# A change to a kernel

A Trainium2 kernel in raw Bass. Each change is traced through the code before it is run; then its result is given, and at the end why.

## The inputs

From the reference program:

~~~python
kernel_name = 'mk_decoder_preln_d1_seqx_r4_a7e439'
~~~

The reference program's inputs, by name, type and shape:

~~~text
x: float32 [4, 512, 512]
itok_BxS_13_99985: int32 [4, 512]
ctx_2048: float32 [4, 512, 512]
L0_attn_Wqk: float32 [512, 512]
L0_attn_bqk: float32 [512]
L0_attn_Wv: float32 [512, 512]
L0_attn_bv: float32 [512]
L0_attn_Wu: float32 [512, 512]
L0_attn_bu: float32 [512]
L0_attn_Wo: float32 [512, 512]
L0_attn_bo: float32 [512]
L0_attn_ln_g: float32 [512]
L0_attn_ln_b: float32 [512]
L0_ffn_W_up: float32 [2048, 512]
L0_ffn_W_gate: float32 [2048, 512]
L0_ffn_W_down: float32 [512, 2048]
~~~

## The kernel

This version passes the check below. Parts that the changes do not touch are left out, as marked.

~~~python
from contextlib import ExitStack
import numpy as np
import concourse.bass as bass
from concourse import mybir
ALU = mybir.AluOpType
ACT = mybir.ActivationFunctionType
AX = mybir.AxisListType
F32 = mybir.dt.float32
F16 = mybir.dt.float16
BF16 = mybir.dt.bfloat16
I32 = mybir.dt.int32
P = 128
B, S, D = 4, 512, 512
FF = 2048
K = D // P
T = S // P
NT = B * T
HD = 32
E = 4
VOCAB = 25000
STEPS = NT + E - 1
C = FF // P
CTX_SCALE = 256.0
HID_SCALE = 8.0
# ... lines 25 to 30 stand in the diff
        return es.enter_context(nc.sbuf_tensor(name, shape, dt))
    def sem(name):
        return es.enter_context(nc.semaphore(name))
    x_v = x.rearrange("b (t p) d -> p (b t) d", p=P)
    tok_v = itok.rearrange("b (t p) -> p (b t)", p=P)
# ... lines 36 to 42 left out
    xs_dram = nc.dram_tensor("sorted_tokens", (NT * P, D), F32, kind="Internal").ap()
    x1_dram = nc.dram_tensor("sorted_residual", (NT * P, D + 1), F32, kind="Internal").ap()
    xs_v = xs_dram.rearrange("(c p) d -> p c d", p=P)
    x1_v = x1_dram.rearrange("(c p) d -> p c d", p=P)
    rows = sb("rows", [P, NT, D + 1])
    w_att = sb("w_att", [P, 4, 2, K, D], F16)
    w_moe = sb("w_moe", [P, E, 2, K, D], F16)
    region = sb("region", [P, 6, T, D])
    stage = sb("stage", [P, 2, T, D])
    nrm = sb("nrm", [P, T, D])
    n2 = sb("n2", [P, T, D])
    tmp = sb("tmp", [P, 2, D])
    tmpA = sb("tmpA", [P, 2, D])
    late = sb("late", [P, 2, FF])
# ... lines 57 to 64 left out
    st = [sb(f"st{i}", [P, T, 6]) for i in range(3)]
    mv = [sb(f"mv{i}", [P, T, 2]) for i in range(3)]
# ... lines 67 to 70 left out
    qs = sb("qs", [P, 3])
    thr = sb("thr", [P, 2, 3])
    hk = sb("hk", [P, 2])
    tok = sb("tok", [P, NT], I32)
    tokf = sb("tokf", [P, NT])
    last = sb("last", [P, E])
# ... lines 77 to 81 left out
    starts_i = sb("starts_i", [P, STEPS], I32)
    own = sb("own", [P, STEPS])
    step_expert = sb("step_expert", [1, STEPS], I32)
    step_tile = sb("step_tile", [1, STEPS], I32)
    step_off = sb("step_off", [1, STEPS], I32)
    resid = rows[:, :, 0:D]
    row_id = rows[:, :, :].bitcast(I32)[:, :, D:D + 1]
    xT = late[:, 0].bitcast(F16).rearrange("p (i k s) -> p i k s", i=2, k=K)
    a32 = late[:, 1, 0:2 * D].rearrange("p (i d) -> p i d", i=2)
    kvm = late[:, 1, 2 * D:3 * D].rearrange("p (k e) -> p k e", k=K)
    head_mask = late[:, 1, 3 * D:4 * D].rearrange("p (k e) -> p k e", k=K)
    rt = region[:, 5, 0, 0:(3 * E + 1 + E) * NT].rearrange("p (e c) -> p e c", c=NT)
    ge, member, before = rt[:, 0:E + 1], rt[:, E + 1:2 * E + 1], rt[:, 2 * E + 1:3 * E + 1]
    scan = region[:, 5, 1, 0:2 * E * NT].rearrange("p (i e c) -> p i e c", i=2, e=E)
    qT, kk, vv, uT, on = [region[:, i] for i in range(5)]
    aT = region[:, 5].rearrange("p a b -> p (a b)").bitcast(F16).rearrange("p (h k s) -> p h k s", h=2, k=K)
    tern = [region[:, 2 * i:2 * i + 2].rearrange("p a b c -> p (a b c)").bitcast(BF16)
            .rearrange("p (c n) -> p c n", c=C) for i in range(3)]
    signs = late[:, :, :].bitcast(BF16).rearrange("p q (s r d) -> p q s r d", s=2, r=T)
# ... lines 101 to 120 stand in the diff
        ident_made pool_const started scatter_out starts_made bias_added rs1_first rs1 rs_o rs_o_last rs2 rs2_last rs3
        w_hi w_lo ctx_mm ctx_hi ctx_lo abs_done abs_mm scale_step
        route_step route_pos steps_made route_mm route_read route_ready
        x_stat x_aggr x_norm t1_mm x_hi x_lo
# ... lines 125 to 132 stand in the diff
            eng.lower_val(value)
        eng.wait_ge(s["started"], 1)
        eng.wait_ge(s[name], value)
    block = es.enter_context(nc.Block())
    @block.sync
    def _(sp):
        for t in range(T):
            sp.dma_start(resid[:, t], x_v[:, t]).then_inc(s[f"x_first{t}"], 16)
        sp.dma_start(att_slot[0], att_v[0]).then_inc(s["att_in0"], 16)
        for i, v in enumerate((bqk, bu, ln_g, ln_b)):
            sp.dma_start(cols[:, i], column(v), allow_slow_non_contiguous=True).then_inc(s["cols_in"], 16)
        sp.dma_start(tok[:, :], tok_v, allow_slow_non_contiguous=True).then_inc(s["tok_in"], 16)
        for m in (1, 2, 3):
            sp.dma_start(att_slot[m], att_v[m]).then_inc(s[f"att_in{m}"], 16)
        sp.dma_start(bv_bc[:, :], bv.partition_broadcast(P)).then_inc(s["rows_in"], 16)
        sp.dma_start(bo_bc[:, :], bo.partition_broadcast(P)).then_inc(s["rows_in"], 16)
        sp.dma_start(resid[:, T:NT], x_v[:, T:NT]).then_inc(s["x_rest"], 16)
        def expert_weights(b):
            sp.dma_start(stage[:, 0], ctx_v[:, bass.ds(b, 1)].rearrange("p a r d -> p (a r) d")).then_inc(
                s["stage_in0"], 16)
        def summed_unit(b, j, slot):
            sp.dma_start(stage[:, slot], unit_v[j][:, bass.ds(b, 1)].rearrange("p a r d -> p (a r) d")).then_inc(
                s[f"stage_in{slot}"], 16)
        def weights(b, first):
            if first:
                sp.wait_ge(s["w_lo"], 1)
                expert_weights(b)
                sp.wait_ge(s["w_lo"], 2)
                summed_unit(b, 0, 1)
            else:
                sp.wait_ge(s["abs_done"], 3 * b - 1)
                expert_weights(b)
                sp.wait_ge(s["abs_done"], 3 * b)
                summed_unit(b, 0, 1)
            sp.wait_ge(s["ctx_mm"], 4 * b + 4)
            summed_unit(b, 1, 0)
            sp.wait_ge(s["abs_done"], 3 * b + 1)
# ... lines 170 to 173 left out
        def unit(g, j):
            sp.dma_start(unit_slot[j], unit_v[j][:, bass.ds(g, 1)].rearrange("p a r d -> p (a r) d")).then_inc(
                s[f"unit_in{j}"], 16)
        def sorted_tile(i):
            sp.dma_start(xs_slot[i % 3], xs_v[:, i]).then_inc(s[f"xs_in{i % 3}"], 16)
        def sorted_residual(b):
            sp.dma_start(rows[:, T * b:T * b + T], x1_v[:, T * b:T * b + T]).then_inc(s[f"x1_in{b}"], 16)
        sp.wait_ge(s["abs_done"], 3 * B - 1)
        unit(0, 0)
        sp.wait_ge(s["abs_done"], 3 * B)
        unit(0, 1)
        sp.wait_ge(s["t1_mm"], T * B)
        unit(0, 2)
        sp.wait_ge(s["scattered"], 16 * NT)
        for i in range(3):
            sorted_tile(i)
        sp.wait_ge(s["sign_b"], 1)
        unit(1, 0)
        sp.wait_ge(s["x1_sent"], 16 * NT)
        sorted_residual(0)
        sp.wait_ge(s["sign_b"], 2)
        unit(1, 1)
        sp.wait_ge(s["sign_b"], 3)
        unit(1, 2)
        for n in range(6):
            sp.wait_ge(s["tx_mm"], n + 1)
            sorted_tile(n + 3)
            if n % 2 == 0:
                sorted_residual(1 + n // 2)
            sp.wait_ge(s["sign_b"], n + 4)
            unit(2 + n // 3, n % 3)
# ... lines 205 to 218 stand in the diff
    def _(pool):
        pool.memset(ones[:, :], 1.0).then_inc(s["pool_const"], 1)
        pool.memset(halfs[:, :], -0.5).then_inc(s["pool_const"], 1)
        pool.wait_ge(s["pool_const"], 2)
# ... lines 223 to 227 left out
        def late_constants():
# ... lines 229 to 237 left out
            pool.iota(starts_i[:, :], pattern=[[P, STEPS]], base=0, channel_multiplier=0).then_inc(s["starts_made"], 1)
            pool.iota(lane_i[:, :], pattern=[[0, 1]], base=0, channel_multiplier=1).then_inc(s["starts_made"], 1)
            pool.iota(row_id.rearrange("p n o -> p (n o)"), pattern=[[P, NT]], base=0, channel_multiplier=1).then_inc(s["starts_made"], 1)
        def rsqrt(i, aggr, wait, tiles, done, k):
            wait_apart(pool, aggr, wait)
            pool.tensor_scalar(ve[i][:, tiles], mv[i][:, tiles, 1], LN_EPS, 0.0, ALU.add, ALU.add).then_inc(s[done], 1)
            pool.wait_ge(s[done], 2 * k + 1)
            pool.tensor_tensor(rs[i][:, tiles], ve[i][:, tiles], halfs[:, tiles], ALU.pow).then_inc(s[done], 1)
# ... lines 246 to 249 left out
        def scatter(b, t):
            pool.wait_ge(s["x2_norm"], T * b + t + 1)
            pool.indirect_dma_start(xs_dram, row_of(T * b + t), n2[:, t], None).then_inc(s["scattered"], 16)
# ... lines 253 to 255 left out
        def batch(b):
            pool.wait_ge(s["x_norm"], T * b + T)
            pool.wait_ge(s["v_bias"], T * b + 1)
            for t in range(T):
                pool.tensor_tensor(resid[:, T * b + t], resid[:, T * b + t], bo_bc[:, :], ALU.add).then_inc(s["bias_added"], 1)
# ... lines 261 to 278 left out
        def step_tables():
# ... lines 280 to 282 left out
            part = [sv[:, i] for i in range(6, 9)]
# ... lines 284 to 300 left out
            count_of(t4, tile, [float(S * m) for m in range(1, B)])
            made_by(pool.tensor_scalar(t4, t4, float(2 * K * S - S), 0.0, ALU.mult, ALU.add))
            made_by(pool.tensor_tensor(t4, t4, tile, ALU.add))
            made_by(pool.tensor_scalar(row, tile, 1.0 / P, 0.0, ALU.mult, ALU.add))
# ... lines 305 to 316 left out
        rsqrt_tile(2, "x2_aggr", T * (B - 1), 0, "rs2_last")
        for t in range(1, T):
            rsqrt_tile(2, "x2_aggr", T * (B - 1), t, "rs2_last")
            scatter(B - 1, t - 1)
# ... lines 321 to 341 stand in the diff
        def first_norm(b1, tiles=range(T)):
            for t in tiles:
                act.wait_ge(s["t1_mm"], T * b1 + t + 1)
                act.activation(xT[:, 0, :, t * P:(t + 1) * P], tr[t % 2].rearrange("p (k s) -> p k s", k=K),
                               ACT.Copy).then_inc(s["x_hi"], 1)
        def split(m):
            act.wait_ge(s[f"att_in{m}"], 16)
            act.activation(w_att[:, m, 0], att_slot[m], ACT.Copy).then_inc(s["w_hi"], 1)
        def ctx_hi(b, k):
            act.wait_ge(s["ctx_mm"], 4 * b + k + 1)
            act.activation(w_moe[:, bass.ds(b, 1), 0, k].rearrange("p a d -> p (a d)"), prep[:, :], ACT.Copy,
                           scale=CTX_SCALE).then_inc(s["ctx_hi"], 1)
        def affine(b, k):
# ... lines 355 to 357 left out
            act.activation(tmpA[:, k % 2], tr[k % 2][:, :], ACT.Identity, bias=cols[:, 3, k:k + 1],
                           scale=cols[:, 2, k:k + 1]).then_inc(s["n_aff"], 1)
        def gated_hi(b, k):
            act.wait_ge(s["a_mul"], K * b + k + 1)
            act.activation(aT[:, 0, k], a32[:, k % 2], ACT.Copy).then_inc(s["a_hi"], 1)
        def v_act(b, t):
            act.wait_ge(s["v_bias"], T * b + t + 1)
            act.activation(vv[:, t], vv[:, t], ACT.Silu).then_inc(s["v_act"], 1)
        def magnitudes(b, j):
            slot, n = ((1, 1), (0, 2), (1, 2))[j]
            act.wait_ge(s[f"stage_in{slot}"], 32 * b + 16 * n)
            act.activation(stage[:, slot], stage[:, slot], ACT.Abs,
                           accum_out=absacc[:, j, bass.ds(b, 1)]).then_inc(s["abs_done"], 1)
        def batch(b, first, last):
            for m in range(K):
# ... lines 373 to 375 left out
                act.activation(tmp[:, m % 2], acc[m % 2][:, :], ACT.Exp, bias=cols[:, 0, m:m + 1]).then_inc(s["q_exp"], 1)
# ... lines 377 to 398 left out
            for t in range(T):
                act.wait_ge(s["tk_mm"], T * b + t + 1)
                act.activation(kk[:, t], tr[t % 2][:, :], ACT.Copy).then_inc(s["k_copy"], 1)
# ... lines 402 to 424 left out
        def u_act(b, m):
            act.wait_ge(s["u_mm"], K * b + m + 1)
            act.activation(uT[:, m], acc[m % 2][:, :], ACT.Silu, bias=cols[:, 1, m:m + 1]).then_inc(s["u_act"], 1)
        def o_copies(b):
            act.wait_ge(s["tn_mm"], K * b)
            for t in range(T):
                act.wait_ge(s["o_mm"], T * b + t + 1)
                act.activation(on[:, t], o_ps[t % 2][:, :], ACT.Copy).then_inc(s["o_copy"], 1)
        def unit_copies(g, j):
            for r in range(T):
                act.wait_ge(s["unit_mm"], T * (3 * g + j) + r + 1)
                if j < 2:
                    dst, src = tern[j][:, bass.ds(T * g + r, 1)].rearrange("p a n -> p (a n)"), q_ps[r][:, :]
                else:
                    dst, src = tern[j][:, T * r:T * r + T, bass.ds(P * g, P)], q_ps[r].rearrange("p (c d) -> p c d", c=T)
                act.activation(dst, src, ACT.Copy).then_inc(s["unit_copy"], 1)
# ... lines 441 to 466 left out
        gated_hi(B - 1, 3)
        unit_copies(0, 0)
        unit_copies(0, 1)
        def xs_hi(i):
# ... lines 471 to 480 stand in the diff
            act.activation(sil, z_ps[:, :], ACT.Silu, scale=1.0 / CTX_SCALE).then_inc(s["z_act"], 1)
            if i + 1 < NT:
                xs_hi(i + 1)
            if i == 0:
                unit_copies(0, 2)
            elif i < 10:
                unit_copies(1 + (i - 1) // 3, (i - 1) % 3)
# ... lines 488 to 523 stand in the diff
            dve.bn_stats(st[i][:, t], src).then_inc(s[stat], 1)
        def aggregate(i, t, stat, n, aggr):
            wait_apart(dve, stat, n)
            dve.bn_aggr(mv[i][:, t], st[i][:, t]).then_inc(s[aggr], 1)
        def normalise(i, dst, src, t, done):
            dve.tensor_scalar(dst, src, mv[i][:, t, 0:1], rs[i][:, t:t + 1], ALU.subtract, ALU.mult).then_inc(s[done], 1)
        def x_tile(n):
            return resid[:, bass.ds(n, 1)].rearrange("p a d -> p (a d)")
        def first_stats(b1):
            for t in range(T):
                tile_stats(0, t, x_tile(T * b1 + t), "x_stat")
            for t in range(T):
                aggregate(0, t, "x_stat", T * b1 + T, "x_aggr")
        def first_norm(b1):
            dve.wait_ge(s["rs1"], 2 * b1)
            dve.wait_ge(s["t1_mm"], T * b1)
            for t in range(T):
                normalise(0, nrm[:, t], x_tile(T * b1 + t), t, "x_norm")
        def first_norm_lo(b1, tiles):
            for t in tiles:
                dve.wait_ge(s["x_hi"], T * b1 + t + 1)
                cut = slice(t * P, (t + 1) * P)
                dve.tensor_tensor(xT[:, 1, :, cut], tr[t % 2].rearrange("p (k s) -> p k s", k=K),
                                  xT[:, 0, :, cut], ALU.subtract).then_inc(s["x_lo"], 1)
        def split(m):
            dve.wait_ge(s["w_hi"], m + 1)
            dve.tensor_tensor(w_att[:, m, 1], att_slot[m], w_att[:, m, 0], ALU.subtract).then_inc(s["w_lo"], 1)
# ... lines 551 to 565 left out
        def routing_starts():
            dve.wait_ge(s["route_mm"], 2)
            route(dve.tensor_copy(scan[:, 0], kv_ps[:, 0:E * NT].rearrange("p (e c) -> p e c", e=E)))
            dve.tensor_tensor(before[:, :, :], kv_ps[:, E * NT:2 * E * NT].rearrange("p (e c) -> p e c", e=E),
                              scan[:, 0], ALU.subtract).then_inc(s["route_read"], 1)
# ... lines 571 to 610 left out
        def gated_mul(b, k, last=False):
# ... lines 612 to 646 left out
        def ctx_lo(b, k):
            dve.wait_ge(s["ctx_hi"], 4 * b + k + 1)
            hi = w_moe[:, bass.ds(b, 1), 0, k].rearrange("p a d -> p (a d)")
            lo = w_moe[:, bass.ds(b, 1), 1, k].rearrange("p a d -> p (a d)")
# ... lines 651 to 739 left out
        def signs_of(g, j):
# ... lines 741 to 744 left out
            else:
                dve.wait_ge(s["u_mm" if q == 0 else "o_mm"], NT)
            dve.tensor_scalar(signs[:, q % 2, 0], unit_slot[j], thr[:, 0, j:j + 1], None, ALU.is_gt).then_inc(s["sign_a"], 1)
            dve.tensor_scalar(signs[:, q % 2, 1], unit_slot[j], thr[:, 1, j:j + 1], -1.0, ALU.is_lt,
                              ALU.mult).then_inc(s["sign_b"], 1)
# ... lines 750 to 761 left out
        dve.tensor_reduce(abssum[:, :], absacc[:, :, :], AX.X, ALU.add).then_inc(s["scale_step"], 1)
# ... lines 763 to 771 left out
        dve.tensor_scalar(qs[:, :], prep[:, 0:3], 1.0 / (FF * D), Q_EPS, ALU.mult, ALU.add).then_inc(s["scale_step"], 1)
        dve.wait_ge(s["scale_step"], 2)
        dve.tensor_scalar(thr[:, 0], qs[:, :], 0.5, None, ALU.mult).then_inc(s["scale_step"], 1)
        dve.tensor_scalar(thr[:, 1], qs[:, :], -0.5, None, ALU.mult).then_inc(s["scale_step"], 1)
        dve.tensor_tensor(hk[:, 1:2], qs[:, 0:1], qs[:, 1:2], ALU.mult).then_inc(s["scale_step"], 1)
        dve.wait_ge(s["scale_step"], 5)
        dve.tensor_scalar(hk[:, 1:2], hk[:, 1:2], qs[:, 2:3], HID_SCALE, ALU.mult, ALU.mult).then_inc(s["scale_step"], 1)
        dve.reciprocal(hk[:, 0:1], qs[:, 0:1]).then_inc(s["scale_step"], 1)
        dve.wait_ge(s["scale_step"], 7)
        dve.tensor_scalar(hk[:, 0:1], hk[:, 0:1], 1.0 / HID_SCALE, None, ALU.mult).then_inc(s["scale_step"], 1)
# ... lines 782 to 793 left out
        def xs_lo(i):
            dve.wait_ge(s["xs_hi"], i + 1)
            hi, lo = (x3T[:, i // T, h, :, (i % T) * P:(i % T + 1) * P] for h in range(2))
            dve.tensor_tensor(lo, tx_ps.rearrange("p (k s) -> p k s", k=K), hi, ALU.subtract).then_inc(s["xs_lo"], 1)
        def y_add(i):
            tile = dve.value_load(step_tile[0:1, i:i + 1], min_val=0, max_val=NT - 1)
            dve.wait_ge(s["y_mm"], i + 1)
            dve.wait_ge(s["y_evac"], i)
            if i < NT and i % T == 0:
# ... lines 803 to 819 stand in the diff
            elif i < 10:
                signs_of(1 + (i - 1) // 3, (i - 1) % 3)
            dve.wait_ge(s["z_act"], i + 1)
            dve.wait_ge(s["h_hi"], i)
# ... lines 824 to 887 stand in the diff
            for i in range(4):
                mm = pe.transpose(dst[:, i * P:(i + 1) * P], src(i), ident[:, :])
            return mm
        def partial(dst, lhs, rhs, pairs, chunks, start, stop):
            steps = [(i, j, k) for k in chunks for i, j in pairs]
            for n, step in enumerate(steps):
                mm = pe.matmul(dst, lhs(*step), rhs(*step), start=(start and n == 0), stop=(stop and n == len(steps) - 1))
            return mm
        ones_b = ones[:, :].bitcast(BF16)
        def keep_busy(bank, n):
            for i in range(n):
                pe.matmul(bank[:, 0:P], ones_b[:, 0:P], ones_b[:, P:2 * P], start=True, stop=True)
        def product(dst, lhs, rhs):
            return partial(dst, lhs, rhs, PARTS, range(K), True, True)
        def first_norm(b1, tiles):
            for t in tiles:
# ... lines 904 to 906 left out
                elif not (isinstance(b1, int) and b1 == 0):
                    pe.wait_ge(s["k_copy"], T * b1 - 1 + t)
                transposes(tr[t % 2], lambda k: nrm[:, t, k * P:(k + 1) * P]).then_inc(s["t1_mm"], 1)
        def ctx_part(b, k):
            pe.wait_ge(s["ctx_lo"], 4 * b + k)
            transposes(prep, lambda r: stage[:, 0, r, k * P:(k + 1) * P]).then_inc(s["ctx_mm"], 1)
# ... lines 913 to 923 left out
        def project(b, bank_free):
# ... lines 925 to 927 left out
            for t in range(T):
# ... lines 929 to 936 left out
                dst = acc[t % 2][:, :]
                lhs, rhs = lambda i, j, k: aT[:, i, k, cut], lambda i, j, k: w_att[:, 3, j, k]
                if bank_free is None and t == 0:
                    for k in range(K):
                        pe.wait_ge(s["a_lo"], K * b + k + 1)
                        mm = partial(dst, lhs, rhs, PARTS, [k], k == 0, k == K - 1)
                    mm.then_inc(s["wo_mm"], 1)
                else:
                    product(dst, lhs, rhs).then_inc(s["wo_mm"], 1)
# ... lines 946 to 955 left out
        def batch(b, first, last):
            if not first:
                pe.wait_ge(s["x_lo"], T * b + T)
            for m in range(K):
# ... lines 960 to 964 left out
                dst = acc[m % 2][:, :]
# ... lines 966 to 1029 left out
            for m in range(K):
                cut = slice(m * P, (m + 1) * P)
                for t in range(T):
                    mm = pe.matmul(kv_ps[:, cut], kk[:, t, cut], vv[:, t, cut], start=(t == 0), stop=(t == T - 1))
# ... lines 1034 to 1037 left out
            for t in range(T):
# ... lines 1039 to 1043 left out
                for k in range(K):
                    cut = slice(k * P, (k + 1) * P)
                    mm = pe.matmul(o_ps[t % 2][:, cut], qT[:, k, t * P:(t + 1) * P], kvm[:, k], start=True, stop=True)
# ... lines 1047 to 1054 left out
        def unit_transposes(g, j):
            u = 3 * g + j
            pe.wait_ge(s["sign_b"], u + 1)
            for r in range(T):
                if u > 0:
                    pe.wait_ge(s["unit_copy"], T * (u - 1) + r + 1)
                for q in range(T):
                    cut = slice(q * P, (q + 1) * P)
                    for h in range(2):
                        mm = pe.matmul(q_ps[r][:, cut], signs[:, u % 2, h, r, cut], ident_b[:, :],
                                         start=(h == 0), stop=(h == 1))
                mm.then_inc(s["unit_mm"], 1)
# ... lines 1067 to 1086 left out
        pe.wait_ge(s["o_copy"], NT)
# ... lines 1088 to 1097 left out
        def first(i):
            w = weights_of(i)
            off = pe.value_load(step_off[0:1, i:i + 1], min_val=0, max_val=(B - 1) * 2 * K * S + S - P)
            pe.wait_ge(s["xs_lo"], min(i, NT - 1) + 1)
            pe.wait_ge(s["h_mul"], i)
            product(z_ps[:, :], lambda i, j, k: sorted_T[:, bass.ds(off + (i * K + k) * S, P)], w).then_inc(s["z_mm"], 1)
        def second(i):
            w = weights_of(i)
            pe.wait_ge(s["h_lo"], i + 1)
            pe.wait_ge(s["y_evac"], i)
            product(y_ps[:, :], lambda i, j, k: hT[:, i, k * P:(k + 1) * P], w).then_inc(s["y_mm"], 1)
        def expert_step(i):
            first(i)
            if i + 1 < NT:
                xs_transpose(i + 1)
            if i > 0:
                second(i - 1)
            if i == 0:
                unit_transposes(0, 2)
            elif i < 10:
                unit_transposes(1 + (i - 1) // 3, (i - 1) % 3)
            pe.wait_ge(s["h_mul"], i + 1)
            pe.wait_ge(s["h_lo"], i)
            transposes(th_ps, lambda k: h32[:, k * P:(k + 1) * P]).then_inc(s["th_mm"], 1)
        pe.wait_ge(s["route_ready"], 3)
# ... lines 1123 to 1189 stand in the diff
        'L0_ffn_W_down']
def kernel(**inputs):
    import concourse.bacc as _bacc
    from concourse.bass_utils import run_bass_kernel_spmd as _run
    nc = _bacc.Bacc("TRN2", target_bir_lowering=False, num_devices=1)
# ... lines 1195 to 1199 left out
    args.append(nc.dram_tensor("out_0_dram", (B, S, D), F32, kind="ExternalOutput").ap())
# ... lines 1201 to 1203 left out
~~~

## The check

Each version is built for the chip and then run in the instruction-level simulator with its race detector on. The run must end, and the outputs must be finite and agree with the reference within bounds. A version can fail by a data race, a semaphore race, a deadlock, NaN or inf, wrong values, a read of memory that it has not written, or a refusal by the build. The simulator fills memory that was never written with NaN and refuses most reads of bytes that still belong to an earlier tile.

## Change 1, to the kernel above

~~~diff
--- before.py
+++ after.py
@@ -25,6 +25,7 @@
 LN_EPS = 1e-5
 Q_EPS = 1e-8
 PARTS = ((0, 0), (1, 0), (0, 1))
+READ = (0, 1, 2, 3, 5, 6, 7)
 def decoder(nc, x, itok, ctx_w, Wqk, bqk, Wv, bv, Wu, bu, Wo, bo, ln_g, ln_b, W_up, W_gate, W_down, out):
     es = ExitStack()
     def sb(name, shape, dt=F32):
@@ -101,20 +102,32 @@
     sorted_T = w_att[:].rearrange("p a b c d -> p (a b c d)")
     x3T = w_att
     att_slot = [stage[:, 0], stage[:, 1], on, n2[:, :, :]]
-    out_slot = [stage[:, 0, t] for t in range(T)]
+    out_slot = [w_moe[:, 0].rearrange("p a b c -> p (a b c)").bitcast(F32).rearrange("p (t d) -> p t d", t=T)[:, t] for t in range(T)]
     unit_slot = [stage[:, 0], stage[:, 1], nrm[:, :, :]]
     xs_slot = [n2[:, i] for i in range(3)]
     sv = w_moe[:, E - 1, 0, 0].bitcast(F32)[:, 0:9 * STEPS].rearrange("p (i j) -> p i j", j=STEPS)
     sil, h32 = tmp[:, 0], tmp[:, 1]
-    x3h = nrm[:, 1].bitcast(F16).rearrange("p (i d) -> p i d", i=2)
     tA = tmpA[:].rearrange("p a b -> p (a b)").bitcast(F16).rearrange("p (i h n) -> p i h n", i=2, h=2)
     hT = tA[:, 1]
-    hid = tA
-    hid_late = n2[:, 0:2].rearrange("p a d -> p (a d)").bitcast(F16).rearrange("p (i h n) -> p i h n", i=2, h=2)
+    H = S // 2
+    x3_flat = nrm[:].rearrange("p a d -> p (a d)")
+    x3_part = x3_flat.rearrange("p (n s) -> p n s", s=H)
+    x3h = stage[:, 1].rearrange("p a d -> p (a d)").bitcast(F16)[:, 0:2 * 7 * H].rearrange("p (h n) -> p h n", h=2)
+    x3S = [w_att[:, 2 * i:2 * i + 2].rearrange("p a b c d -> p (a b c d)")[:, 0:2 * 7 * 2 * H] for i in range(2)]
+    x3S_in = [v.rearrange("p (h c s) -> p h c s", h=2, s=H) for v in x3S]
+    x3S_part = [v.rearrange("p (h n k s) -> p h n k s", h=2, n=7, k=2) for v in x3S]
+    sums_late = late[:, :, :].bitcast(BF16).rearrange("p i (j c n) -> p i j c n", j=2, c=C // 2)
+    sums_stage = stage[:, 0].rearrange("p a d -> p (a d)").bitcast(BF16).rearrange("p (j c n) -> p j c n", j=2, c=C // 2)
+    top, bottom = slice(0, C // 2), slice(C // 2, C)
+    A11, A12, A21, A22 = [[tern[j][:, c, k] for j in range(2)] for c in (top, bottom) for k in (slice(0, D // 2), slice(D // 2, D))]
+    S1, S2, S3, S4 = [sums_late[:, 0, j] for j in range(2)], [sums_late[:, 1, j] for j in range(2)], A21, [sums_stage[:, j] for j in range(2)]
+    u11, u21, u12, u22 = [n2[:, i] for i in range(4)]
+    g11, g21, g12, g22 = tmp[:, 0], tmp[:, 1], tmpA[:, 0], tmpA[:, 1]
+    hid = w_moe[:, 1].rearrange("p a b c -> p (a b c)").rearrange("p (u h q s) -> p u h q s", u=4, h=2, q=2)
     ps = [es.enter_context(nc.psum_tensor(f"bank{i}", [P, 512], F32)) for i in range(8)]
     acc, tr, kv_ps, o_ps, prep = ps[0:2], ps[2:4], ps[4], ps[5:7], ps[7]
     z_ps, y_ps, tx_ps, th_ps, q_ps = ps[0], ps[1], ps[2], ps[3], ps[4:8]
-    ffy_ps, up_ps, gate_ps = ps[0:4], ps[4], ps[5]
+    ffy_ps, wk_ps = ps[0:4], ps[4:8]
     names = """x_first0 x_first1 x_first2 x_first3 x_rest cols_in rows_in tok_in att_in0 att_in1 att_in2
         att_in3 stage_in0 stage_in1 scattered x1_sent x1_in0 x1_in1 x1_in2 x1_in3 xs_in0 xs_in1 xs_in2 unit_in0 unit_in1 unit_in2
         out_done0 out_done1 out_done2 out_done3
@@ -125,8 +138,8 @@
         q_mm q_exp q_clip q_elu tn_mm n_aff a_mul a_hi a_lo v_mm v_bias v_act wo_mm x1_done
         x2_stat x2_aggr x2_norm tk_mm k_copy u_mm u_act kv_mm kv_evac o_mm o_copy o_stat o_aggr o_norm
         tx_mm xs_hi xs_lo z_mm z_act h_mul th_mm h_hi h_lo y_mm y_evac sign_a sign_b unit_mm unit_copy
-        x3_stat x3_aggr x3_norm x3_hi x3_lo x3_in
-        up_mm gate_mm up_act hid_mul hid_hi hid_lo down_mm down_last out_made""".split()
+        x3_stat x3_aggr x3_norm x3_sum x3_hi x3_lo x3_hi_in x3_lo_in up_sums gate_sums
+        up_mm up_copy up_add up_act gate_mm gate_copy gate_add hid_mul hid_hi hid_lo down_mm out_made""".split()
     s = {n: sem(n) for n in names}
     def wait_apart(eng, name, value):
         if not isinstance(value, int):
@@ -205,14 +218,19 @@
         for i in range(9, NT):
             sp.wait_ge(s["tx_mm"], i - 2)
             sorted_tile(i)
-        def x3_turned(b):
-            for t in range(T):
-                sp.wait_ge(s["x3_lo"], T * b + t + 1)
-                sp.dma_start_transpose(
-                    out=x3T[:, b, :, :, t * P:(t + 1) * P].rearrange("p i k s -> p (i k) s"),
-                    in_=x3h.rearrange("p i d -> p (i d)")).then_inc(s["x3_in"], 16)
+        def x3_turned(b, p):
+            for h in range(2):
+                sp.wait_ge(s["x3_lo" if h else "x3_hi"], 2 * b + p + 1)
+                sp.dma_start_transpose(out=x3S_in[b % 2][:, h, :, p * P:(p + 1) * P], in_=x3h[:, h]).then_inc(
+                    s["x3_lo_in" if h else "x3_hi_in"], 16)
+        sp.wait_ge(s["z_mm"], 11)
         for b in range(B):
-            x3_turned(b)
+            if b == 1:
+                sp.wait_ge(s["z_mm"], STEPS)
+            elif b > 1:
+                sp.wait_ge(s["gate_mm"], 7 * T * (b - 1))
+            for p in range(2):
+                x3_turned(b, p)
         for t in range(T):
             sp.wait_ge(s[f"out_done{t}"], 16 * B)
     @block.gpsimd
@@ -321,21 +339,52 @@
         scatter(B - 1, T - 1)
         pool.memset(halfs[:, :], -0.5).then_inc(s["scatter_out"], 1)
         scatter_residual(B - 1)
-        def third_rsqrt(i):
-            rsqrt(0, "x3_aggr", i + 1, slice(0, 1), "rs3", i)
+        def third_rsqrt(k):
+            rsqrt(0, "x3_aggr", 2 * k + 2, slice(2 * (k % 2), 2 * (k % 2) + 2), "rs3", k)
+        def x3_lo(k):
+            pool.wait_ge(s["x3_hi"], k + 1)
+            if k > 0:
+                pool.wait_ge(s["x3_lo_in"], 16 * k)
+            pool.tensor_tensor(x3h[:, 1], x3_flat[:, 0:7 * H], x3h[:, 0], ALU.subtract).then_inc(s["x3_lo"], 1)
+        def gate_sum(dst, a, b, op, n):
+            if n > 0:
+                pool.wait_ge(s["gate_sums"], n)
+            pool.tensor_tensor(dst, a, b, op).then_inc(s["gate_sums"], 1)
         def send_out(b):
             for t in range(T):
                 pool.wait_ge(s["out_made"], T * b + t + 1)
                 pool.indirect_dma_start(out_rows, bass.IndirectOffsetOnAxis(ap=row_id[:, T * b + t], axis=0),
                                         out_slot[t], None).then_inc(s[f"out_done{t}"], 16)
-        for t in range(T):
-            third_rsqrt(t)
+        def hid_lo(n, q, u, g):
+            pool.wait_ge(s["hid_hi"], 4 * n + q + 1)
+            pool.tensor_tensor(hid[:, u, 1].rearrange("p q s -> p (q s)"), g, hid[:, u, 0].rearrange("p q s -> p (q s)"),
+                               ALU.subtract).then_inc(s["hid_lo"], 1)
+        third_rsqrt(0)
+        third_rsqrt(1)
+        pool.wait_ge(s["unit_copy"], 12 * T)
+        gate_sum(S1[1], A21[1], A22[1], ALU.add, 0)
+        x3_lo(0)
+        gate_sum(S3[1], A11[1], A21[1], ALU.subtract, 1)
+        gate_sum(S2[1], S1[1], A11[1], ALU.subtract, 2)
+        x3_lo(1)
+        gate_sum(S4[1], A12[1], S2[1], ALU.subtract, 3)
+        def group(b, t):
+            n = T * b + t
+            if n < NT - 1:
+                hid_lo(n, 0, 0, g11)
+                hid_lo(n, 1, 3, g22)
+            if b + 1 < B and t % 2 == 0:
+                third_rsqrt(2 * b + 2 + t // 2)
+            if b + 1 < B and t % 2 == 1:
+                x3_lo(2 * b + 2 + t // 2)
+            if n < NT - 1:
+                hid_lo(n, 2, 1, g21)
+                hid_lo(n, 3, 2, g12)
+            if t == 0 and b > 0:
+                send_out(b - 1)
         for b in range(B):
             for t in range(T):
-                if b + 1 < B:
-                    third_rsqrt(T * (b + 1) + t)
-                if t == 0 and b > 0:
-                    send_out(b - 1)
+                group(b, t)
         send_out(B - 1)
     @block.scalar
     def _(act):
@@ -471,10 +520,11 @@
             act.wait_ge(s["tx_mm"], i + 1)
             act.activation(x3T[:, i // T, 0, :, (i % T) * P:(i % T + 1) * P], tx_ps.rearrange("p (k s) -> p k s", k=K),
                            ACT.Copy).then_inc(s["xs_hi"], 1)
-        def x3_hi(i):
-            act.wait_ge(s["x3_norm"], i + 1)
-            act.wait_ge(s["x3_in"], 16 * i)
-            act.activation(x3h[:, 0], nrm[:, 0], ACT.Copy).then_inc(s["x3_hi"], 1)
+        def x3_hi(k):
+            act.wait_ge(s["x3_sum"], 4 * k + 4)
+            if k > 0:
+                act.wait_ge(s["x3_hi_in"], 16 * k)
+            act.activation(x3h[:, 0], x3_flat[:, 0:7 * H], ACT.Copy).then_inc(s["x3_hi"], 1)
         def expert_step(i):
             act.wait_ge(s["z_mm"], i + 1)
             act.wait_ge(s["h_mul"], i)
@@ -488,36 +538,45 @@
             act.wait_ge(s["th_mm"], i + 1)
             act.wait_ge(s["y_mm"], i)
             act.activation(hT[:, 0], th_ps[:, :], ACT.Copy).then_inc(s["h_hi"], 1)
-            if 14 <= i < 14 + T:
-                x3_hi(i - 14)
+            if i in (11, 14):
+                x3_hi((i - 11) // 3)
         xs_hi(0)
         for i in range(STEPS):
             expert_step(i)
-        def group(b, t, first, nxt, ends=False):
-            for cc in range(4):
-                cf = C * b + 4 * t + cc
-                act.wait_ge(s["up_mm"], cf + 1)
-                act.wait_ge(s["hid_mul"], cf)
-                act.activation(sil, up_ps[:, :], ACT.Silu, scale=qs[:, 0:1]).then_inc(s["up_act"], 1)
-                act.wait_ge(s["hid_mul"], cf + 1)
-                if not (first and cc < 2) and not (ends and cc >= 2):
-                    act.wait_ge(s["down_mm"], cf - 1)
-                if first and cc == 1:
-                    act.wait_ge(s["y_mm"], STEPS)
-                dst = hid_late if ends and cc >= 2 else hid
-                act.activation(dst[:, cc % 2, 0], h32, ACT.Copy).then_inc(s["hid_hi"], 1)
-                if nxt and cc == 2:
-                    x3_hi(T * (b + 1) + t)
-        def batch3(b, first, nxt):
-            group(b, 0, first, nxt)
-            with act.Fori(1, T if nxt else T - 1) as t:
-                group(b, t, False, nxt)
-            if not nxt:
-                group(b, T - 1, False, False, True)
-        batch3(0, True, True)
-        with act.Fori(1, B - 1) as b:
-            batch3(b, False, True)
-        batch3(B - 1, False, False)
+        def silu(n, q, dst, src):
+            act.activation(dst, src, ACT.Silu, scale=qs[:, 0:1]).then_inc(s["up_act"], 1)
+        def hid_hi(n, q, u, g):
+            act.wait_ge(s["hid_mul"], 4 * n + q + 1)
+            if n > 0:
+                act.wait_ge(s["down_mm"], 4 * n - 4 + (1, 3, 2, 4)[q])
+            act.activation(hid[:, u, 0].rearrange("p q s -> p (q s)"), g, ACT.Copy).then_inc(s["hid_hi"], 1)
+        def group(b, t):
+            n = T * b + t
+            act.wait_ge(s["up_mm"], 7 * n + 1)
+            act.activation(u22, wk_ps[14 * n % 4][:, :], ACT.Copy).then_inc(s["up_copy"], 1)
+            if n > 0:
+                hid_hi(n - 1, 3, 2, g12)
+            act.wait_ge(s["up_add"], 7 * n + 2)
+            silu(n, 0, u11, u11)
+            act.wait_ge(s["up_add"], 7 * n + 4)
+            silu(n, 1, u22, u22)
+            act.wait_ge(s["up_add"], 7 * n + 6)
+            silu(n, 2, u21, u21)
+            act.wait_ge(s["up_add"], 7 * n + 7)
+            silu(n, 3, u12, u12)
+            act.wait_ge(s["gate_mm"], 7 * n + 1)
+            if n == 0:
+                act.wait_ge(s["y_mm"], STEPS)
+            act.activation(g22, wk_ps[(14 * n + 7) % 4][:, :], ACT.Copy).then_inc(s["gate_copy"], 1)
+            hid_hi(n, 0, 0, g11)
+            if b + 1 < B and t % 2 == 1:
+                x3_hi(2 * b + 2 + t // 2)
+            hid_hi(n, 1, 3, g22)
+            hid_hi(n, 2, 1, g21)
+        for b in range(B):
+            for t in range(T):
+                group(b, t)
+        hid_hi(NT - 1, 3, 2, g12)
     @block.vector
     def _(dve):
         def tile_stats(i, t, src, stat):
@@ -803,17 +862,35 @@
                 dve.wait_ge(s[f"x1_in{i // T}"], 16)
             dve.scalar_tensor_tensor(out=x_tile(tile), in0=y_ps[:, :], scalar=own[:, i:i + 1], in1=x_tile(tile),
                                      op0=ALU.mult, op1=ALU.add).then_inc(s["y_evac"], 1)
-        def x3_stats(i):
-            dve.bn_stats(st[0][:, 0], x_tile(i)).then_inc(s["x3_stat"], 1)
-            wait_apart(dve, "x3_stat", i + 1)
-            dve.bn_aggr(mv[0][:, 0], st[0][:, 0]).then_inc(s["x3_aggr"], 1)
-        def x3_normalise(i):
-            dve.wait_ge(s["rs3"], 2 * i + 2)
-            dve.wait_ge(s["x3_lo"], i)
-            normalise(0, nrm[:, 0], x_tile(i), 0, "x3_norm")
-        def x3_lo(i):
-            dve.wait_ge(s["x3_hi"], i + 1)
-            dve.tensor_tensor(x3h[:, 1], nrm[:, 0], x3h[:, 0], ALU.subtract).then_inc(s["x3_lo"], 1)
+        def x3_stats(k):
+            b, p = k // 2, k % 2
+            for i in range(2):
+                tile_stats(0, 2 * p + i, x_tile(T * b + p + 2 * i), "x3_stat")
+            for i in range(2):
+                aggregate(0, 2 * p + i, "x3_stat", 2 * k + 2, "x3_aggr")
+        def x3_normalise(k):
+            b, p = k // 2, k % 2
+            dve.wait_ge(s["rs3"], 2 * k + 2)
+            if k > 0:
+                dve.wait_ge(s["x3_lo"], k)
+            left, right = x_tile(T * b + p), x_tile(T * b + p + 2)
+            normalise(0, nrm[:, 0], left, 2 * p, "x3_norm")
+            normalise(0, x3_part[:, 7], right[:, 0:H], 2 * p + 1, "x3_norm")
+            normalise(0, x3_part[:, 2], right[:, H:S], 2 * p + 1, "x3_norm")
+        def x3_sums(k):
+            def less(dst, a, b):
+                dve.tensor_tensor(x3_part[:, dst], x3_part[:, a], x3_part[:, b], ALU.subtract).then_inc(s["x3_sum"], 1)
+            dve.wait_ge(s["x3_norm"], 3 * k + 3)
+            less(3, 7, 0)
+            less(4, 2, 7)
+            dve.wait_ge(s["x3_sum"], 4 * k + 1)
+            less(5, 2, 3)
+            dve.wait_ge(s["x3_sum"], 4 * k + 3)
+            less(6, 1, 5)
+        def up_sum(dst, a, b, op, n):
+            if n > 0:
+                dve.wait_ge(s["up_sums"], n)
+            dve.tensor_tensor(dst, a, b, op).then_inc(s["up_sums"], 1)
         def expert_step(i):
             if i == 0:
                 signs_of(0, 2)
@@ -824,64 +901,112 @@
             dve.tensor_tensor(h32, z_ps[:, :], sil, ALU.mult).then_inc(s["h_mul"], 1)
             if i + 1 < NT:
                 xs_lo(i + 1)
-            if 15 <= i:
-                x3_lo(i - 15)
             if i > 0:
                 y_add(i - 1)
-            if 14 <= i < 14 + T:
-                x3_normalise(i - 14)
+            if i in (10, 13):
+                x3_normalise((i - 10) // 3)
+            if i in (11, 14):
+                x3_sums((i - 11) // 3)
             dve.wait_ge(s["h_hi"], i + 1)
             dve.tensor_tensor(hT[:, 1], th_ps[:, :], hT[:, 0], ALU.subtract).then_inc(s["h_lo"], 1)
-            if 13 <= i < 13 + T:
-                if i == 13:
-                    dve.wait_ge(s["y_evac"], i)
-                x3_stats(i - 13)
+            if i in (8, 9):
+                dve.wait_ge(s["y_evac"], i)
+                x3_stats(i - 8)
+            if i == 10:
+                dve.wait_ge(s["unit_copy"], 12 * T)
+                up_sum(S1[0], A21[0], A22[0], ALU.add, 0)
+            if i == 12:
+                up_sum(S3[0], A11[0], A21[0], ALU.subtract, 1)
+            if i == 15:
+                up_sum(S2[0], S1[0], A11[0], ALU.subtract, 2)
+            if i == 16:
+                up_sum(S4[0], A12[0], S2[0], ALU.subtract, 3)
         xs_lo(0)
         for i in range(STEPS):
             expert_step(i)
-        y_add(STEPS - 1)
-        def finish(b, last):
-            if not last:
-                dve.wait_ge(s["down_mm"], C * b + C)
-            for t in range(T):
-                if last:
-                    dve.wait_ge(s["down_last"], t + 1)
+        def finish(b, tiles, parts):
+            for t, part in zip(tiles, parts):
+                dve.wait_ge(s["down_mm"], part)
+                if b > 0:
+                    dve.wait_ge(s[f"out_done{t}"], 16 * b)
                 dve.scalar_tensor_tensor(out=out_slot[t], in0=ffy_ps[t][:, :], scalar=hk[:, 1:2],
                                          in1=x_tile(T * b + t), op0=ALU.mult, op1=ALU.add).then_inc(s["out_made"], 1)
-        def group(b, t, begins, first, nxt, ends=False):
-            for cc in range(4):
-                cf = C * b + 4 * t + cc
-                if begins and cc == 1 and not first:
-                    finish(b - 1, False)
-                if nxt and cc == 0:
-                    x3_stats(T * (b + 1) + t)
-                if nxt and cc == 1:
-                    x3_normalise(T * (b + 1) + t)
-                dve.wait_ge(s["up_act"], cf + 1)
-                dve.wait_ge(s["gate_mm"], cf + 1)
-                dve.wait_ge(s["hid_hi"], cf)
-                dve.wait_ge(s["hid_lo"], cf)
-                dve.scalar_tensor_tensor(out=h32, in0=sil, scalar=hk[:, 0:1], in1=gate_ps[:, :], op0=ALU.mult,
-                                         op1=ALU.mult).then_inc(s["hid_mul"], 1)
-                dve.wait_ge(s["hid_hi"], cf + 1)
-                dst = hid_late if ends and cc >= 2 else hid
-                dve.tensor_tensor(dst[:, cc % 2, 1], h32, dst[:, cc % 2, 0], ALU.subtract).then_inc(s["hid_lo"], 1)
-                if nxt and cc == 2:
-                    x3_lo(T * (b + 1) + t)
-        def batch3(b, first, nxt):
-            group(b, 0, True, first, nxt)
-            with dve.Fori(1, T if nxt else T - 1) as t:
-                group(b, t, False, False, nxt)
-            if not nxt:
-                group(b, T - 1, False, False, False, True)
-            if not first:
-                for t in range(T):
-                    dve.wait_ge(s[f"out_done{t}"], 16 * b)
-        batch3(0, True, True)
-        with dve.Fori(1, B - 1) as b:
-            batch3(b, False, True)
-        batch3(B - 1, False, False)
-        finish(B - 1, True)
+        def gated(n, q, u, g):
+            dve.wait_ge(s["up_act"], 4 * n + q + 1)
+            dve.scalar_tensor_tensor(out=g, in0=u, scalar=hk[:, 0:1], in1=g, op0=ALU.mult, op1=ALU.mult).then_inc(
+                s["hid_mul"], 1)
+        def hid_lo(n, q, u, g):
+            dve.wait_ge(s["hid_hi"], 4 * n + q + 1)
+            dve.tensor_tensor(hid[:, u, 1].rearrange("p q s -> p (q s)"), g, hid[:, u, 0].rearrange("p q s -> p (q s)"),
+                              ALU.subtract).then_inc(s["hid_lo"], 1)
+        def group(b, t):
+            n = T * b + t
+            ends = n == NT - 1
+            nxt = 2 * b + 2 + t // 2 if b + 1 < B else None
+            def up_of(out, m, other):
+                dve.wait_ge(s["up_mm"], 7 * n + m + 1)
+                dve.tensor_tensor(out, wk_ps[(14 * n + m) % 4][:, :], other, ALU.add).then_inc(s["up_add"], 1)
+            def gate_of(out, m, other):
+                dve.wait_ge(s["gate_mm"], 7 * n + m + 1)
+                dve.tensor_tensor(out, wk_ps[(14 * n + 7 + m) % 4][:, :], other, ALU.add).then_inc(s["gate_add"], 1)
+            dve.wait_ge(s["up_copy"], n + 1)
+            if n > 0:
+                dve.wait_ge(s["hid_mul"], 4 * n)
+            up_of(u12, 1, u22)
+            if n == 0:
+                y_add(STEPS - 1)
+            up_of(u11, 2, u22)
+            dve.wait_ge(s["up_add"], 7 * n + 1)
+            up_of(u21, 3, u12)
+            if t == 1 and b > 0:
+                finish(b - 1, (2, 3), (16 * b + 4, 16 * b + 4))
+            if nxt is not None and t % 2 == 1:
+                x3_normalise(nxt)
+            dve.wait_ge(s["up_add"], 7 * n + 3)
+            up_of(u22, 4, u21)
+            up_of(u12, 4, u12)
+            dve.wait_ge(s["up_add"], 7 * n + 4)
+            up_of(u21, 5, u21)
+            dve.wait_ge(s["up_add"], 7 * n + 5)
+            up_of(u12, 6, u12)
+            if nxt is not None and t % 2 == 0:
+                x3_stats(nxt)
+            if nxt is not None and t % 2 == 1:
+                x3_sums(nxt)
+            if n > 0:
+                dve.wait_ge(s["hid_lo"], 4 * n)
+            dve.wait_ge(s["gate_copy"], n + 1)
+            gate_of(g12, 1, g22)
+            gate_of(g11, 2, g22)
+            dve.wait_ge(s["gate_add"], 7 * n + 1)
+            gate_of(g21, 3, g12)
+            dve.wait_ge(s["gate_add"], 7 * n + 2)
+            gated(n, 0, u11, g11)
+            if t == 0 and b > 0:
+                finish(b - 1, (0, 1), (16 * b + 2, 16 * b + 2))
+            dve.wait_ge(s["gate_add"], 7 * n + 3)
+            gate_of(g22, 4, g21)
+            gate_of(g12, 4, g12)
+            if ends:
+                hid_lo(n, 0, 0, g11)
+            dve.wait_ge(s["gate_add"], 7 * n + 4)
+            gate_of(g21, 5, g21)
+            gated(n, 1, u22, g22)
+            dve.wait_ge(s["gate_add"], 7 * n + 5)
+            gate_of(g12, 6, g12)
+            dve.wait_ge(s["gate_add"], 7 * n + 6)
+            gated(n, 2, u21, g21)
+            if ends:
+                hid_lo(n, 1, 3, g22)
+            dve.wait_ge(s["gate_add"], 7 * n + 7)
+            gated(n, 3, u12, g12)
+            if ends:
+                hid_lo(n, 2, 1, g21)
+                hid_lo(n, 3, 2, g12)
+        for b in range(B):
+            for t in range(T):
+                group(b, t)
+        finish(B - 1, range(T), [4 * NT - 3 + i for i in range(T)])
     @block.tensor
     def _(pe):
         def transposes(dst, src):
@@ -1123,67 +1248,85 @@
         xs_transpose(0)
         for i in range(STEPS):
             expert_step(i)
-        def two_pass(dst, w, cf_c, b):
-            for i in range(2):
-                for k in range(K):
-                    mm = pe.matmul(dst, w[:, bass.ds(cf_c, 1), k * P:(k + 1) * P].rearrange("p a n -> p (a n)"),
-                                     x3T[:, bass.ds(b, 1), i, k].rearrange("p a s -> p (a s)"),
-                                     start=(i == 0 and k == 0), stop=(i == 1 and k == K - 1))
+        def part(bank, w, c, slot, m):
+            for q in range(2):
+                for h in range(2):
+                    for k in range(2):
+                        mm = pe.matmul(wk_ps[bank][:, q * H:(q + 1) * H], w[:, c + q, k * P:(k + 1) * P],
+                                       x3S_part[slot][:, h, m, k], start=(h == 0 and k == 0), stop=(h == 1 and k == 1))
             return mm
-        def down(cf, c, parity, start, stop):
-            pe.wait_ge(s["hid_lo"], cf + 1)
-            for t in range(T):
-                for i in range(2):
-                    mm = pe.matmul(ffy_ps[t][:, :], hid[:, parity, i, t * P:(t + 1) * P],
-                                     tern[2][:, bass.ds(c, 1)].rearrange("p a n -> p (a n)"),
-                                     start=(start and i == 0), stop=(stop and i == 1))
+        def down(c, u, tiles, begins, ends):
+            for t in tiles:
+                for q in range(2):
+                    for h in range(2):
+                        mm = pe.matmul(ffy_ps[t][:, :], hid[:, u, h, q, (t % 2) * P:(t % 2 + 1) * P], tern[2][:, c + q],
+                                       start=(begins and q == 0 and h == 0), stop=(ends and q == 1 and h == 1))
+            return mm
+        def downs(n, i):
+            t, b = n % T, n // T
+            u, c, tiles, lo = ((0, 2 * t, (0, 1), 1), (1, C // 2 + 2 * t, (0, 1), 3),
+                               (3, C // 2 + 2 * t, (2, 3), 2), (2, 2 * t, (2, 3), 4))[i]
+            pe.wait_ge(s["hid_lo"], 4 * n + lo)
+            if t == 0 and i % 2 == 0:
+                if b > 0:
+                    pe.wait_ge(s["out_made"], T * (b - 1) + i + 2)
+                else:
+                    pe.wait_ge(s["y_evac"], STEPS)
+            down(c, u, tiles, t == 0 and i % 2 == 0, t == T - 1 and i % 2 == 1).then_inc(s["down_mm"], 1)
+        def group(b, t):
+            n, slot, c = T * b + t, b % 2, 2 * t
+            def up(m, w, x):
+                if m == 4:
+                    pe.wait_ge(s["up_copy"], n + 1)
+                elif m > 4:
+                    pe.wait_ge(s["up_add"], 7 * n + READ[m - 4])
+                elif n > 0:
+                    pe.wait_ge(s["gate_add"], 7 * n - 7 + READ[m + 3])
+                part((14 * n + m) % 4, w[0], c, slot, x).then_inc(s["up_mm"], 1)
+            def gate(m, w, x):
+                if m == 4:
+                    pe.wait_ge(s["gate_copy"], n + 1)
+                elif m > 4:
+                    pe.wait_ge(s["gate_add"], 7 * n + READ[m - 4])
+                else:
+                    pe.wait_ge(s["up_add"], 7 * n + READ[m + 3])
+                part((14 * n + 7 + m) % 4, w[1], c, slot, x).then_inc(s["gate_mm"], 1)
+            def downs_before(i):
+                if n > 0:
+                    downs(n - 1, i)
+            up(0, A11, 0)
+            up(1, S2, 5)
+            if n == 0:
+                second(STEPS - 1)
+            up(2, A12, 1)
+            up(3, S3, 4)
+            downs_before(0)
+            up(4, S1, 3)
+            up(5, A22, 6)
+            up(6, S4, 2)
+            downs_before(1)
+            gate(0, A11, 0)
+            gate(1, S2, 5)
+            gate(2, A12, 1)
+            gate(3, S3, 4)
+            downs_before(2)
+            gate(4, S1, 3)
+            gate(5, A22, 6)
+            gate(6, S4, 2)
+            downs_before(3)
+        pe.wait_ge(s["up_sums"], 4)
+        pe.wait_ge(s["gate_sums"], 4)
+        for b in range(B):
+            pe.wait_ge(s["x3_hi_in"], 32 * b + 32)
+            pe.wait_ge(s["x3_lo_in"], 32 * b + 32)
+            for t in range(T):
+                group(b, t)
+        c = C // 2 - 2
+        for t, (first, then) in enumerate((((0, 1), (1, 3)), ((0, 1), (1, 3)), ((3, 3), (2, 4)), ((3, 3), (2, 4)))):
+            for u, lo in (first, then):
+                pe.wait_ge(s["hid_lo"], 4 * NT - 4 + lo)
+                mm = down(c + C // 2 if u in (1, 3) else c, u, (t,), False, u == then[0])
             mm.then_inc(s["down_mm"], 1)
-        def group(b, t, begins, first, nxt, ends=False):
-            for cc in range(4):
-                c = 4 * t + cc
-                cf = C * b + c
-                begin = first and cc == 0
-                if not begin:
-                    pe.wait_ge(s["up_act"], cf)
-                two_pass(up_ps[:, :], tern[0], c, b).then_inc(s["up_mm"], 1)
-                if begin:
-                    second(STEPS - 1)
-                if not begin:
-                    pe.wait_ge(s["hid_mul"], cf)
-                two_pass(gate_ps[:, :], tern[1], c, b).then_inc(s["gate_mm"], 1)
-                if begins and cc == 0:
-                    if not first:
-                        down(cf - 1, C - 1, 1, False, True)
-                elif not (ends and cc > 0):
-                    if begins and cc == 1:
-                        if first:
-                            pe.wait_ge(s["y_evac"], STEPS)
-                        else:
-                            pe.wait_ge(s["out_made"], T * b)
-                    down(cf - 1, c - 1, (cc - 1) % 2, begins and cc == 1, False)
-        pe.wait_ge(s["unit_copy"], 12 * T)
-        pe.wait_ge(s["x3_in"], 16 * T)
-        def batch3(b, first, nxt):
-            if not first:
-                pe.wait_ge(s["x3_in"], 16 * T * b + 16 * T)
-            group(b, 0, True, first, nxt)
-            with pe.Fori(1, T if nxt else T - 1) as t:
-                group(b, t, False, False, nxt)
-            if not nxt:
-                group(b, T - 1, False, False, False, True)
-        batch3(0, True, True)
-        with pe.Fori(1, B - 1) as b:
-            batch3(b, False, True)
-        batch3(B - 1, False, False)
-        for t in range(T):
-            for cc in range(4):
-                src = hid if cc < 2 else hid_late
-                for i in range(2):
-                    if t == 0:
-                        pe.wait_ge(s["hid_lo" if i else "hid_hi"], C * B - 3 + cc)
-                    mm = pe.matmul(ffy_ps[t][:, :], src[:, cc % 2, i, t * P:(t + 1) * P], tern[2][:, C - 4 + cc],
-                                   start=False, stop=(cc == 3 and i == 1))
-            mm.then_inc(s["down_last"], 1)
     es.close()
 _INS = ['x', 'itok_BxS_13_99985', 'ctx_2048', 'L0_attn_Wqk', 'L0_attn_bqk', 'L0_attn_Wv', 'L0_attn_bv', 'L0_attn_Wu',
         'L0_attn_bu', 'L0_attn_Wo', 'L0_attn_bo', 'L0_attn_ln_g', 'L0_attn_ln_b', 'L0_ffn_W_up', 'L0_ffn_W_gate',
~~~

### Trace

1. Hunks, in order.
   - `READ` is added.
   - Views: `out_slot` becomes w_moe[:,0], `hid` w_moe[:,1], x3h stage[:,1], x3S w_att halves. S1 and S2 go in `late`, S3 over A21, S4 in stage[:,0]. The u's are n2[0..3] and the g's are tmp/tmpA. `wk_ps` is banks 4-7.
   - Semaphores: x3_sum, x3_hi_in, x3_lo_in, up_sums, gate_sums and the copy/add pairs are new; down_last goes.
   - SP: transposes per pair of tiles.
   - Pool: rsqrt per pair, x3_lo, gate sums, hid_lo, send_out.
   - ACT: x3_hi at steps 11 and 14, silu, hid_hi.
   - DVE: stats, normalise, sums, up_of, gate_of, gated, finish.
   - PE: seven products each for up and gate, then `downs`.

2. Do the views fit? x3S takes 2*7*2*256 = 7168 of the 8192 halves in two w_att blocks. x3h takes 3584 of 4096. hid is 4*2*2*256 = 4096, exactly w_moe[:,1]. sums_late is 2*8*256 = 4096 bf16 per half of `late`. All fit.

3. Is the algebra right? Parts 0, 1, 7, 2 are B11, B21, B12, B22. `less` gives 3 = B12-B11, 4 = B22-B12, 5 = B22-part 3, 6 = B21-part 5. The PE pairs are (A11,0), (S2,5), (A12,1), (S3,4), (S1,3), (A22,6), (S4,2). Then u11 = P1+P2; u12 becomes P1+P6, adds P5, adds S4·B22; u21 adds S3·part 4 and A22·part 6; u22 takes P5 over u21. This is the Winograd form with the sign of part 6 folded in. S3 overwrites A21 after S1 has read it, because `up_sum` waits `up_sums` n and `gate_sum` does likewise.

4. Does the first transpose overwrite sorted tokens still in use? x3S[0] covers w_att[:,0:2], sorted tiles 0-7. SP has `sp.wait_ge(s["z_mm"], 11)`, so steps 0-10 are complete. The lines that build step_tile are left out. If step i has tile at least i-3, which the three extra steps in STEPS suggest, step 11 needs tile 8 or later. For b=1 the wait is z_mm STEPS; for b=2 it is gate_mm 28, the end of batch 0's products.

5. Is x3 computed from finished rows? Step 8 waits y_evac 8, so y_add 0-7 are in; tiles 0-3 are complete under the same reading of step_tile. normalise(0) at step 10 waits rs3 2; normalise(1) at step 13 waits rs3 4 and x3_lo 1. Pool runs both rsqrts before its unit_copy wait, and x3_lo(0) needs only ACT's x3_hi(0) at step 11. The ring moves.

6. PSUM bank reuse: up m at n uses (14n+m)%4. Its previous user is gate m+3 of n-1 for m<4, guarded by gate_add 7n-7+READ[m+3]. With additions 1, 1, 1, 2, 1, 1 for m=1..6, READ = (0,1,2,3,5,6,7) counts both reads of product 4. For n=1, up(0) uses bank 14%4 = 2, last used by gate(3) at (7+3)%4 = 2, and waits gate_add 3. The count matches.

7. Is g22 overwritten by ACT while Pool still reads it in hid_lo(n-1,1)? ACT waits gate_mm 7n+1. PE issues gate(0) after downs(n-1,1), which waited hid_lo 4(n-1)+3; Pool reads g22 at count 4(n-1)+2. PE matmuls complete in program order, so that wait covers it. At n=0, `act.wait_ge(s["y_mm"], STEPS)` protects hT.

8. Counts on down_mm. `downs(n, i)` ends with `.then_inc(s["down_mm"], 1)`, and the only other increments are the four in the final loop. Group n runs downs(n-1, 0..3), and n=0 runs none. So downs(n', i) brings the count to 4n'+i+1. Check: hid_hi(n,0) waits 4n-3, which is downs(n-1,0), freeing slot u=0; hid_hi(n,1) waits 4n-1, which is downs(n-1,2), freeing u=3. The tail of finish waits 61, 62, 63, 64: downs(14,3) leaves 60 and the last loop adds four. The scale is consistent.

9. Do the mid-kernel finishes use this scale? In group(b, 0), `finish(b - 1, (0, 1), (16 * b + 2, 16 * b + 2))`. For b=1, n=4, DVE waits down_mm 18. Batch 0's last accumulation into tiles 0 and 1 is downs(3,1), count 4*3+2 = 14, and all of batch 0 ends at downs(3,3), count 16. Value 18 is downs(4,1), in the next batch, issued by PE in group n=5.

10. Can PE reach downs(4,1) while DVE stands there? In group n=4 DVE has issued gate_of g12, g11, g21, so gate_add is 28+3 = 31, and then gated(4,0) before finish.
    - PE at n=4: gate(5) needs 29, gate(6) needs 30, and downs(3,2) and (3,3) need hid_lo 14 and 16. DVE had already passed hid_lo 16. All pass; down_mm becomes 16.
    - PE at n=5: up(0) needs gate_add 28+READ[3] = 31 and passes. up(1) needs 28+READ[4] = 33. The 32nd and 33rd increments are `gate_of(g22, 4, g21)` and `gate_of(g12, 4, g12)`, which DVE issues only after finish. PE stops.

11. Is there a second barrier? downs(4,0) has t=0, i=0, b=1, so it waits out_made T*0+0+2 = 2. out_made is raised only inside finish, whose first wait is down_mm 18. Even with free banks, PE would need finish and finish would need PE. The cycle is closed twice.

12. Could another engine release it? ACT's next step needs up_add and hid_mul from DVE; Pool's hid_lo(4,1) needs hid_hi past DVE's gated(4,1), behind finish. Neither increments down_mm or out_made.

13. The t=1 call asks 16b+4 = 20 at n=5, where PE has finished at most downs(4,3) = 20. downs(4,2) would itself wait out_made 4, which needs that same finish(2,3): the same fault again, met later.

14. Forecast: batch 0 should proceed. At the first group of batch 1 DVE would wait for down_mm 18 with the count held at 16, PE would wait for gate_add 33 with it held at 31, and no engine could move. This happens on every schedule and precedes any output comparison, so a hang is expected.

Verdict before the run: it deadlocks (chance of passing: 3 in 100).

### Result

The version deadlocked.

~~~text
DeadlockException: Deadlock detected!
simulate(): machine quiescent with 43 timeline(s) still parked — deadlock:
  core 0 I-10524: parked on SemWait { wait: SyncWait { sync_type: semaphore, id: 222, ant_name: Some("gate_add"), wait_mode: sem_ge_imm, wait_value: Some(33), wait_reg: None }, receive_overhead_ns: 29 }
  core 0 I-1054
~~~

## Trying a fix

Steps 9, 10 and 13 found this fault. The message's `gate_add` 33 is PE's wait before up(1) of group 5; the count stays 31 behind DVE's `finish`. The targets must be 16*b-2 and 16*b: batch b-1's own last `downs`, for tiles 0-1 and 2-3.

~~~diff
--- before.py
+++ after.py
@@ -960,5 +960,5 @@
             up_of(u21, 3, u12)
             if t == 1 and b > 0:
-                finish(b - 1, (2, 3), (16 * b + 4, 16 * b + 4))
+                finish(b - 1, (2, 3), (16 * b, 16 * b))
             if nxt is not None and t % 2 == 1:
                 x3_normalise(nxt)
@@ -984,5 +984,5 @@
             gated(n, 0, u11, g11)
             if t == 0 and b > 0:
-                finish(b - 1, (0, 1), (16 * b + 2, 16 * b + 2))
+                finish(b - 1, (0, 1), (16 * b - 2, 16 * b - 2))
             dve.wait_ge(s["gate_add"], 7 * n + 3)
             gate_of(g22, 4, g21)
~~~

For b=1 the waits become 14 and 16. PE reaches both inside group 4, before any accumulation of batch 1, which `out_made` 2 and 4 hold back. Pool's `send_out(0)` then gets its four tiles early in group 5. The later batches shift by 16. The tail's 61 to 64 already fit. What remains is a race or a value fault in code that the hang kept from running; the printed waits show none. Chance of passing: 90 in 100.

The patched version passed the check.

The pass confirms that the counts, 14 and 16 for batch 1's two calls, can be reached, and that no second fault shows in simulation; the patched version was not run on a chip. The patch cures the fault: each `finish` still waits for the last product into its own tiles. The try's "must be" is too strict: for the first call, 16*b-2 is the smallest count that covers tiles 0 and 1, and 16*b can be reached there as well, since PE gets to 16 in group 4 without anything that DVE issues after that wait. It gives up nothing of the change, keeping both calls in their places. Neither hunk was run alone, so the run proves neither by itself.

## Why change 1 failed

The deciding rule is the code's own semaphore counts: a wait value has to be reachable by increments that do not themselves depend on what the waiting engine does later. Before the change, `dve.wait_ge(s["down_mm"], C * b + C)`, called as `finish(b - 1, False)`, asked for exactly the finished batch's own products. The Trainium skill's hang-debugging page lists an unsatisfiable set of semaphore waits as a usual cause of kernel-level hangs, so a chip would hang too (not run).

The trace in hindsight. Steps 9 to 11 decided it. Three phrases are false and change nothing. Step 4, "steps 0-10 are complete": z_mm 11 shows that all their `first` products are done, not that all of these steps are complete, but in the printed code those are the products of these steps that read `sorted_T`. Step 5, "needs only ACT's x3_hi(0)": on Pool it also stands behind `pool.wait_ge(s["unit_copy"], 12 * T)`, 48, and a gate_sum. Step 12, "ACT's next step needs up_add and hid_mul": at n=4 ACT's pending hid_hi(4,1) needs hid_mul 18; its down_mm 15 is met and all of group 4's up_add are in. Step 13's bound, "at most downs(4,3) = 20", is true but loose: with the first cycle gone, PE would stop at gate(1), needing up_add 40 with DVE at 38, so downs(4,1) = 18 is the most. Steps 4 and 5 rest on left-out step_tile lines; the patched version's pass supports them in simulation.

To carry over. When a consumer is moved into a software-pipelined loop whose producer runs one group behind, recount each wait value from the producer's increments, and check that the producer can reach it without anything the waiting engine issues later.
